# A change to a kernel

A Trainium2 kernel in raw Bass. Each change is traced through the code before it is run; then its result is given, and at the end why.

## The inputs

From the reference program:

~~~python
kernel_name = 'mk_decoder_postln_d2_seqx_r8_3a38f2'
~~~

The reference program's inputs, by name, type and shape:

~~~text
x: float32 [16, 64, 512]
ctx_4096: float32 [16, 64, 512]
mask_1x1xSxS2_ff0: float32 [1, 1, 64, 64]
L0_attn_wq: float32 [4096, 512]
L0_attn_wk: float32 [1024, 512]
L0_attn_wv: float32 [1024, 512]
L0_attn_wo: float32 [512, 4096]
L0_xattn_Wq: float32 [512, 64]
L0_xattn_Wkv: float32 [1024, 64]
L0_xattn_Wout: float32 [64, 512]
L0_xattn_b_out: float32 [64]
L0_xattn_g: float32 [1, 64, 1]
L0_ffn_gate_q: int32 [1792, 512]
L0_ffn_gate_s: float32 [1792, 4]
L0_ffn_up_q: int32 [1792, 512]
L0_ffn_up_s: float32 [1792, 4]
L0_ffn_down_q: int32 [512, 1792]
L0_ffn_down_s: float32 [512, 14]
L1_attn_w_qkv: float32 [512, 6144]
L1_attn_w_o: float32 [4096, 512]
L1_xattn_q_proj_w: float32 [4096, 512]
L1_xattn_k_proj_w: float32 [1024, 512]
L1_xattn_v_proj_w: float32 [1024, 512]
L1_xattn_o_proj_w: float32 [512, 4096]
L1_xattn_q_norm_w: float32 [128]
L1_xattn_k_norm_w: float32 [128]
L1_ffn_W_base: float32 [512, 512]
L1_ffn_b_base: float32 [512]
L1_ffn_W_gate: float32 [8, 512]
L1_ffn_W_thr: float32 [512]
L1_ffn_b_thr: float32 [1]
L1_ffn_A_w: float32 [8, 16, 512]
L1_ffn_B_w: float32 [8, 512, 16]
~~~

## The kernel

This version passes the check below. Parts that the changes do not touch are left out, as marked.

~~~python
from contextlib import ExitStack
import concourse.bass as bass
from concourse import mybir
F32 = mybir.dt.float32
F32R = mybir.dt.float32r
I32 = mybir.dt.int32
ALU = mybir.AluOpType
ACT = mybir.ActivationFunctionType
AX_X = mybir.AxisListType.X
P = 128
B, S, DM = 16, 64, 512
TOK = B * S
NT = TOK // P
KT = DM // P
NKV, G, HD = 8, 4, 128
HALF = TOK // 2
EPS = 1e-5
# ... lines 18 to 31 left out
def units(rms):
    q = [("q", g, n) for n in range(2) for g in range(G)]
    if rms:
        return [("kv", 0, n) for n in range(4)] + q
    return [("k", 0, 0), ("k", 0, 1)] + q + [("v", 0, 0), ("v", 0, 1)]
def events(text):
    out = []
    for word in text.split():
        age = word.count("-")
        word = word.rstrip("-")
        out.append((word[:2], int(word[2:]), age))
# ... lines 43 to 55 stand in the diff
    return [e for e in ev if attend or not e[2]]
def later(events, kinds, by):
    out, held = [], []
    for e in events:
# ... lines 60 to 68 left out
def program(nc, a):
    with ExitStack() as ctx:
# ... lines 71 to 74 left out
        X = keep("X", [P, NT * DM])
# ... lines 76 to 85 left out
        onecol = keep("onecol", [P, 16])
        banks = ctx.enter_context(nc.psum_tensor("banks", [P, 8 * 512], F32))
        pb = [banks[:, i * 512:(i + 1) * 512] for i in range(8)]
# ... lines 89 to 91 left out
        with ExitStack() as sa:
            def sb(name, shape, dt=F32):
                return sa.enter_context(nc.sbuf_tensor(name, shape, dt))
# ... lines 95 to 98 left out
            kst = sb("kst", [P, NT, HD])
            sq = sb("sq", [P, 8, 2 * S])
# ... lines 101 to 103 left out
            vh = sb("vh", [P, NT, HD], F32R)
            vl = sb("vl", [P, NT, HD], F32R)
# ... lines 106 to 109 left out
            vst = sb("vst", [P, NT, HD])
# ... lines 111 to 115 left out
            junk = sb("junk", [P, HD])
            kss = sb("kss", [P, NT])
            kms = sb("kms", [P, NT])
            rk = sb("rk", [P, NT])
            qms = sb("qms", [P, 4, 8])
# ... lines 121 to 126 stand in the diff
            x_wraw = sb("x_wraw", [P, 2, XW])
            x_wh = sb("x_wh", [P, 2, XW], F32R)
            x_wl = sb("x_wl", [P, 2, XW], F32R)
# ... lines 130 to 165 left out
            def sb(name, shape, dt=F32):
                return sf.enter_context(nc.sbuf_tensor(name, shape, dt))
# ... lines 168 to 177 left out
        with ExitStack() as sg:
            def sb(name, shape, dt=F32):
                return sg.enter_context(nc.sbuf_tensor(name, shape, dt))
# ... lines 181 to 196 left out
            g_ws = sb("g_ws", [P, 2, NT])
            g_wr = sb("g_wr", [P, NT])
# ... lines 199 to 205 stand in the diff
            (w_hi, w_lo), (x_hi, x_lo) = w, x
            nc.tensor.matmul(out, w_hi, x_hi, start=start, stop=False)
            nc.tensor.matmul(out, w_hi, x_lo, start=False, stop=False)
            return nc.tensor.matmul(out, w_lo, x_hi, start=False, stop=stop)
        def xtile(t):
            return X[:, t * DM:(t + 1) * DM] if isinstance(t, int) else X[:, bass.ds(t * DM, DM)]
        const_in = sem("const_in")
# ... lines 213 to 227 left out
        LN_NORMS = {"attn0": 0, "xattn0": 1, "ffn0": 2, "attn1": 3, "xattn1": 4, "ffn1": 5}
# ... lines 229 to 236 left out
            w_hi=48, w_ready=48,
            vt_done=16, v_hi=16, v_ready=16,
# ... lines 239 to 245 stand in the diff
        ld_b = sem("ld_b")
        xs = {n: sem("x_" + n) for n in (
            "w0", "w1", "w2", "wneg", "wsp", "wos", "woc", "u", "u_out", "bm", "bc", "zero", "cin", "ctin0", "ctin1", "xhi", "xsp", "chi",
            "csp", "k", "kneg", "kexp", "kt", "ekt", "g", "gt", "m", "krz", "mr", "q", "qmax", "qsub", "qexp",
            "qsum", "qrec", "qn", "qt", "qcp", "out", "oc", "osq", "var", "sd", "rd", "y", "r", "xcp")}
        fs = {n: sem("f_" + n) for n in (
# ... lines 252 to 258 stand in the diff
        def dve_norm_stats(dve, name, t, src):
            n = 8 * LN_NORMS[name]
# ... lines 261 to 264 left out
            nc.vector.tensor_scalar(var_eps[:, t:t + 1], mv[:, t, 1:2], EPS, None, ALU.add).then_inc(ln_stat, 1)
# ... lines 266 to 270 left out
        def dve_normalise(dve, name, t, src, dst):
            dve.wait_ge(ln_rstd, 8 * LN_NORMS[name] + t + 1)
            nc.vector.tensor_scalar(dst, src, mv[:, t, 0:1], rstd[:, t:t + 1],
                                    ALU.subtract, ALU.mult).then_inc(ln_done, 1)
# ... lines 275 to 292 left out
        class Stage:
            def __init__(self, name, index, rms, before, w_in, w_out, bias_in, per_head_bias, scale):
                self.name, self.index, self.rms, self.before = name, index, rms, before
                self.w_in, self.w_out, self.bias_in = w_in, w_out, bias_in
                self.per_head_bias, self.scale = per_head_bias, scale
                self.units = units(rms)
                self.k_c, self.v_c, self.q_c = (0, 1, 2) if rms else (0, 5, 1)
            def unit_read(self, i, u):
                if u < 0:
                    i, u = i - 1, u + 12
                if self.rms:
# ... lines 304 to 308 left out
            def last_unit_of(self, c):
                if self.rms and c < 2:
# ... lines 311 to 314 left out
            def need(self, eng, name, n):
                if isinstance(n, int) and n <= 0:
                    return
                eng.wait_ge(*self.at(name, n))
        stages = [
            Stage("attn0", 0, False, None, a["a0_in"], a["a0_out"], a["causal"], False, HD ** -0.5),
            Stage("attn1", 1, False, "ffn0", a["a1_in"], a["a1_out"], a["alibi"], True, HD ** -0.5),
# ... lines 322 to 325 left out
        def spread_rows(col):
            return col.rearrange("p (c o) -> p c o", o=1).to_broadcast([P, 8, S])
# ... lines 328 to 336 left out
        def sp_attention(sp, st):
# ... lines 338 to 354 left out
            if st.before:
                sp.wait_ge(*stage_end(st.before))
            if st.name == "attn0":
# ... lines 358 to 363 left out
                sp.dma_start(ident[:, :], a["ident"]).then_inc(const_in, 16)
            if not st.per_head_bias:
                sp.dma_start(bias[:, 0, :], st.bias_in).then_inc(ld_b, 16)
# ... lines 367 to 372 stand in the diff
                sp.dma_start(X[:, :].rearrange("p (t d) -> p t d", t=NT), a["x"]).then_inc(x_in, 16)
            load_bias(0)
            st.need(sp, "w_ready", 5)
            load_w(0, 5, 4)
            def step(i, more):
                if more:
# ... lines 379 to 384 left out
                for c in range(4):
                    if more:
# ... lines 387 to 390 left out
                if more:
# ... lines 392 to 395 left out
            with sp.Fori(1, NKV - 1) as i:
                step(i, True)
            step(NKV - 1, False)
        def pe_attention(pe, st):
            def unit(i, u):
# ... lines 401 to 414 left out
                else:
                    for m in range(2):
                        t = 2 * n + m
                        for k in range(KT):
                            last = mm3(bank[:, 2 * m * HD:2 * (m + 1) * HD],
# ... lines 420 to 422 left out
            def scores(i, pair):
                wait(pe, *st.unit_read(i, (7 if st.rms else 5) + 4 * (pair // 2)))
                if st.rms:
                    st.need(pe, "kt_ready", 2 * i + 2)
                st.need(pe, "s_out", 4 * i + pair)
                for c in range(2):
                    for m in range(4):
                        col = pair * 2 * P + m * S
                        last = nc.tensor.matmul(pb[2][:, (4 * c + m) * S:(4 * c + m + 1) * S],
                                                q_sb[:, 4 * (pair % 2) + m, c * P:(c + 1) * P], k_sb[:, col:col + S],
# ... lines 433 to 446 stand in the diff
                    st.need(pe, "ss_out", 4 * i)
                else:
# ... lines 449 to 452 left out
            def transpose_v(i, n):
                if st.name == "attn0" and isinstance(i, int) and i == 0 and n == 0:
                    pe.wait_ge(const_in, 16)
# ... lines 456 to 481 left out
            def project_out(i, t, tail):
                st.need(pe, "o_ready", 8 * i + 2 * (t // 2) + 2)
                st.need(pe, "x_added", 8 * i + t - 1 if tail and t else 8 * i + t)
                if tail and t == 1:
                    st.need(pe, *(("ss_out", 32) if st.rms else ("v_ready", 16)))
# ... lines 487 to 494 left out
            def run(i, events, tail=False):
                for kind, n, age in events:
                    j = i - age
                    if kind == "U_":
# ... lines 499 to 505 stand in the diff
                    elif kind == "VT":
                        transpose_v(j, n)
# ... lines 508 to 512 left out
                        project_out(j, n, tail and age == 1)
            if st.name != "attn0":
                pe.wait_ge(const_set, 2)
# ... lines 516 to 521 stand in the diff
                run(i, schedule(st.rms, True, True))
            run(NKV - 1, schedule(st.rms, "last", True))
            for kind, t, age in schedule(st.rms, False, True):
                run(NKV, [(kind, t, age)], True)
# ... lines 526 to 529 left out
                if kind == "WO" and t >= 2 and st.name != "attn0":
                    pe_transpose_tile(pe, st.name, t - 2, pb[t % 2], st.unit_read(NKV, -1))
# ... lines 532 to 535 left out
            if st.name != "attn0":
                pe_transpose_tile(pe, st.name, NT - 2, pb[0], st.unit_read(NKV, -1))
# ... lines 538 to 540 left out
            if st.name != "attn0":
                pe_transpose_tile(pe, st.name, NT - 1, pb[1], st.unit_read(NKV, -1))
        def act_attention(act, st):
            def unit(i, u):
# ... lines 545 to 550 left out
                        nc.scalar.activation(junk[:, :], kst[:, 2 * n + m, :], ACT.Square,
                                             accum_out=kss[:, 2 * n + m:2 * n + m + 1]).then_inc(A["k_ss"], 1)
                    return
# ... lines 554 to 560 stand in the diff
                    nc.scalar.activation(q_sb[:, :, g * S:(g + 1) * S], bank[:, :].rearrange("p (c s) -> p c s", c=8),
                                         ACT.Copy).then_inc(A["q_free" if st.rms else "proj_free"], 1)
                else:
# ... lines 564 to 566 left out
            def k_scale(i, n):
                st.need(act, "kt_done", 2 * i + n + 1)
                st.need(act, "kf_ready", 1)
# ... lines 570 to 578 left out
            def run(i, events):
                for kind, n, age in events:
# ... lines 581 to 598 left out
                    elif kind == "WS":
                        if n == 0:
                            st.need(act, "wo_done", 8 * j)
                        act.wait_ge(ld_o[n], 16 * (NKV * st.index + j + 1))
                        nc.scalar.activation(woh[:, n, :], raw[:, n, :], ACT.Copy).then_inc(A["wo_hi"], 1)
            if st.before:
                act.wait_ge(*stage_end(st.before))
            run(0, later(schedule(st.rms, True, False), ("SC",), 2))
            run(1, later(schedule(st.rms, True, True), ("SC",), 2))
            with act.Fori(2, NKV - 1) as i:
                run(i, later(schedule(st.rms, True, True), ("SC",), 2))
            run(NKV - 1, later(schedule(st.rms, "last", True), ("SC",), 2))
            for kind, t, age in schedule(st.rms, False, True):
                run(NKV, [(kind, t, age)])
# ... lines 613 to 628 left out
        def dve_attention(dve, st):
# ... lines 630 to 638 left out
            def k_mean_square(i, n):
                st.need(dve, "k_ss", 8 * i + 2 * n + 2)
                nc.vector.tensor_scalar(kms[:, 2 * n:2 * n + 2], kss[:, 2 * n:2 * n + 2], 1.0 / HD, EPS,
                                        ALU.mult, ALU.add).then_inc(A["k_ms"], 1)
            def k_normalise(i, n):
                st.need(dve, "k_rs", 4 * i + n + 1)
                for m in range(2):
                    t = 2 * n + m
                    last = nc.vector.tensor_scalar(kst[:, t, :], kst[:, t, :], rk[:, t:t + 1], None, ALU.mult)
                last.then_inc(A["k_nrm"], 1)
            def v_low(i, n):
# ... lines 650 to 662 stand in the diff
                st.need(dve, "sc_done", 4 * i + pair + 1)
                st.need(dve, "t_done", 4 * (i - 1) + pair + 1)
                if st.per_head_bias:
# ... lines 666 to 668 left out
                if st.rms:
                    st.need(dve, "q_rs", 4 * i + 2 * (pair // 2) + 2)
                    nc.vector.tensor_tensor(rows, pb[2][:, :].rearrange("p (c s) -> p c s", c=8),
                                            spread_rows(rq[:, pair, :]), ALU.mult).then_inc(A["s_out"], 1)
                    st.need(dve, "s_out", 4 * i + pair + 1)
                    nc.vector.tensor_tensor(by_row(sc_sb, pair), by_row(sc_sb, pair), b, ALU.add).then_inc(A["s_msk"], 1)
                    st.need(dve, "s_msk", 4 * i + pair + 1)
                else:
                    for c in range(2):
                        last = nc.vector.scalar_tensor_tensor(
                            sc_sb[:, pair, 4 * c:4 * c + 4, :],
                            pb[2][:, c * 4 * S:(c + 1) * 4 * S].rearrange("p (t s) -> p t s", t=4), st.scale, b[:, c],
                            ALU.mult, ALU.add)
                    last.then_inc(A["s_out"], 1)
                    st.need(dve, "s_out", 4 * i + pair + 1)
                nc.vector.tensor_reduce(smax[:, pair, :], rows, AX_X, ALU.max).then_inc(A["s_max"], 1)
                st.need(dve, "s_max", 4 * i + pair + 1)
                nc.vector.tensor_tensor(rows, rows, spread_rows(smax[:, pair, :]), ALU.subtract).then_inc(A["s_sub"], 1)
            def sums(i, pair):
                st.need(dve, "exp_done", 4 * i + pair + 1)
                nc.vector.tensor_reduce(ssum[:, pair, :], sc_sb[:, pair, :, :], AX_X, ALU.add).then_inc(A["s_sum"], 1)
                st.need(dve, "s_sum", 4 * i + pair + 1)
                nc.vector.reciprocal(rs[:, pair, :], ssum[:, pair, :]).then_inc(A["s_rec"], 1)
            def run(i, events):
                for kind, n, age in events:
                    j = i - age
                    if kind == "U_":
                        unit(j, n)
                        if st.rms and 1 <= n < 5:
                            k_mean_square(j, n - 1)
                        if st.rms and 2 <= n < 6:
                            k_normalise(j, n - 2)
# ... lines 701 to 706 stand in the diff
                    elif kind == "SU":
                        sums(j, n)
# ... lines 709 to 719 left out
                    elif kind == "WO":
                        st.need(dve, "wo_done", 8 * j + n + 1)
                        bank = wo_bank(n, isinstance(i, int) and i == NKV and age == 1)
                        nc.vector.tensor_tensor(xtile(n), bank[:, :], xtile(n), ALU.add).then_inc(A["x_added"], 1)
# ... lines 724 to 727 left out
            def order(project, attend):
                both = []
                for e in schedule(st.rms, project, attend):
# ... lines 731 to 734 left out
            if st.before:
                dve.wait_ge(*stage_end(st.before))
# ... lines 737 to 743 stand in the diff
            run(0, order(True, False))
            if not st.before:
                dve.wait_ge(x_in, 16)
            run(1, order(True, True))
            with dve.Fori(2, NKV - 1) as i:
                run(i, order(True, True))
            run(NKV - 1, order("last", True))
            for kind, t, age in order(False, True):
                run(NKV, [(kind, t, age)])
# ... lines 753 to 756 left out
                if kind == "WO":
                    st.need(dve, "x_added", 56 + t + 1)
                    dve_norm_stats(dve, st.name, t, xtile(t))
                    if t >= 1:
                        dve_normalise(dve, st.name, t - 1, xtile(t - 1), xtile(t - 1))
# ... lines 762 to 765 left out
            dve_normalise(dve, st.name, NT - 1, xtile(NT - 1), xtile(NT - 1))
# ... lines 767 to 775 left out
        def pool_attention(pool, st):
            def split_chunk(i, c):
                slot = c if c < 5 else 4
                pool.wait_ge(ld_w[c], 16 * (NKV * st.index + i + 1))
                st.need(pool, "proj_done", 12 * (i - 1) + st.last_unit_of(c) + 1)
                src = raw[:, slot, :]
                hi, lo = (w[:, c].rearrange("p k n -> p (k n)") for w in (wh, wl))
                carry_waits(pool, pool_passed)
                nc.gpsimd.tensor_scalar(hi, src, 1.0, 0.0, ALU.mult, ALU.add).then_inc(A["w_hi"], 1)
                st.need(pool, "w_hi", 6 * i + c + 1)
                nc.gpsimd.tensor_tensor(lo, src, f32(hi), ALU.subtract).then_inc(A["w_ready"], 1)
            def split_v(i, n):
                st.need(pool, "kv_free", 4 * i + 2 * n + 2)
                st.need(pool, "pv_done", 4 * (i - 1) + 2 * n + 2)
                hi, lo, src = vh[:, 4 * n:4 * n + 4, :], vl[:, 4 * n:4 * n + 4, :], vst[:, 4 * n:4 * n + 4, :]
                carry_waits(pool, pool_passed)
                nc.gpsimd.tensor_scalar(hi, src, 1.0, 0.0, ALU.mult, ALU.add).then_inc(A["v_hi"], 1)
                st.need(pool, "v_hi", 2 * i + n + 1)
                nc.gpsimd.tensor_tensor(lo, src, f32(hi), ALU.subtract).then_inc(A["v_ready"], 1)
            def normalise(i, pair):
                st.need(pool, "s_rec", 4 * i + pair + 1)
                rows = sc_sb[:, pair, :, :]
                nc.gpsimd.tensor_tensor(rows, rows, spread_rows(rs[:, pair, :]), ALU.mult).then_inc(A["p_ready"], 1)
            def k_root(i, n):
                st.need(pool, "k_ms", 4 * i + n + 1)
                nc.gpsimd.tensor_tensor(rk[:, 2 * n:2 * n + 2], kms[:, 2 * n:2 * n + 2], mhalf[:, 0:2],
                                        ALU.pow).then_inc(A["k_rs"], 1)
            def q_root(i, j):
                n, c = j // 2, j % 2
                st.need(pool, "ss_out", 4 * i + j + 1)
                nc.gpsimd.tensor_tensor(rq[:, 2 * n:2 * n + 2, 4 * c:4 * c + 4], qms[:, 2 * n:2 * n + 2, 4 * c:4 * c + 4],
                                        mhalf[:, 0:8].rearrange("p (a m) -> p a m", a=2), ALU.pow).then_inc(A["q_rs"], 1)
# ... lines 808 to 836 stand in the diff
                    if before:
                        normalise(i - 1, 2)
                        normalise(i - 1, 3)
                    if more:
                        split_chunk(i + 1, 0)
                    normalise(i, 0)
                    if more:
                        split_chunk(i + 1, 1)
                    normalise(i, 1)
                    if more:
                        for c in range(2, 6):
                            split_chunk(i + 1, c)
            if st.before:
                pool.wait_ge(*stage_end(st.before))
            for c in range(2):
                split_chunk(0, c)
            if not st.before:
                pool.wait_ge(x0_ready, 4)
            for c in range(2, 6):
                split_chunk(0, c)
            step(0, False, True)
# ... lines 858 to 863 stand in the diff
                pool_split_ffn1(pool, 0)
                pool_split_ffn1(pool, 1)
# ... lines 866 to 907 left out
        X_PE = x_order("QT0' K3' KT2' M1'' Q3' KT3' QT1' OUT1'' KT4' XT''' QT2' KT5' Q0 QT3' KT6' VAR'' K0 KT7' "
                     "QT4' Q1 G0' Q2 QT5' M0' KT0 K1 QT6' G1' QT7' KT1 K2 OUT0' ")
        X_DVE = x_order("qs0' kn0' qm1' kz'' qs1' y''' m0'' kn1' sm0' bn''' qm2' kn2' xn''' qs2' sm1' kn3' m1'' "
                     "qm3' qs3' sm2' sm3' xl''' qm0 ")
        X_ACT = x_order("gt1'' qe1' kc1' qc7'' ke4' ke5' qe2' qc0' kc2' ke6' ke7' ch xhi kc3' qe3' qc1' kc4' "
                     "xh''' qc2' kc5' sq'' qc3' kc6' ln'' qc4' oc'' kc7' rd'' gt0' ke0 ke1 qc5' qe0 qc6' ke2 "
                     "kc0 ke3 ")
        X_POOL = x_order("xl2 cl en4' en5' en6' en7' r'' en0 rs'' en1 en2 cp'' en3 ")
        def x_run(eng, order, event, after=None):
# ... lines 917 to 1038 left out
        def act_xattn_setup(act, part):
# ... lines 1040 to 1054 left out
            nc.scalar.activation(x_xh[:, :], xtile(0), ACT.Copy).then_inc(xs["xhi"], 1)
        def act_xattn(act):
            act.wait_ge(xs["bc"], 1)
            def event(kind, u, q):
# ... lines 1059 to 1063 left out
                elif kind == "xhi" and not (isinstance(q, int) and q == 0):
                    wait(act, xs["q"], 8 * q)
                    nc.scalar.activation(x_xh[:, :], xtile(q), ACT.Copy).then_inc(xs["xhi"], 1)
# ... lines 1067 to 1118 left out
        def dve_xattn_setup(dve, part):
            if part == 0:
                dve.wait_ge(xs["w1"], 32)
                nc.vector.tensor_reduce(x_wos[:, :], x_wo[:, :, :], AX_X, ALU.add).then_inc(xs["wos"], 1)
                nc.vector.memset(x_eps[:, :], EPS)
                dve.wait_ge(xs["wos"], 1)
                nc.vector.scalar_tensor_tensor(
                    x_woc[:, :, :], x_wos[:, :].rearrange("p (k o) -> p k o", o=1).to_broadcast([P, 4, S]), -1.0 / S,
                    x_wo[:, :, :], ALU.mult, ALU.add).then_inc(xs["woc"], 1)
# ... lines 1128 to 1130 left out
        def dve_xattn(dve):
            def event(kind, u, q):
                pair = slice(2 * (u % 2), 2 * (u % 2) + 2)
                heads = x_e[:, pair, :].rearrange("p b (h d) -> p (b h) d", h=XH)
                if kind == "kn":
                    wait(dve, xs["k"], 8 * q + 2 * u + 2)
                    wait(dve, xs["kexp"], 8 * (q - 1) + 2 * u + 2)
                    nc.vector.tensor_reduce(x_knm[:, 2 * u:2 * u + 2], x_k2, AX_X, ALU.min).then_inc(xs["kneg"], 1)
                elif kind == "qm":
                    wait(dve, xs["q"], 8 * q + 2 * u + 2)
                    nc.vector.tensor_reduce(x_qmx[:, u % 2, :], x_q2, AX_X, ALU.max).then_inc(xs["qmax"], 1)
# ... lines 1142 to 1147 left out
                elif kind == "sm":
                    wait(dve, xs["qexp"], 4 * q + u + 1)
                    nc.vector.tensor_reduce(x_qs[:, u % 2, :], heads, AX_X, ALU.add).then_inc(xs["qsum"], 1)
# ... lines 1151 to 1170 left out
                elif kind == "y":
# ... lines 1172 to 1174 left out
                    nc.vector.scalar_tensor_tensor(x_y[:, :], x_oc[:, :], x_bg[:, 1:2], x_rd[:, :], ALU.mult,
                                                   ALU.mult).then_inc(xs["y"], 1)
                elif kind == "bn":
# ... lines 1178 to 1183 left out
                    nc.vector.tensor_scalar(var_eps[:, 0:1], mv[:, 0, 1:2], EPS, None, ALU.add).then_inc(ln_stat, 1)
                elif kind == "xn":
# ... lines 1186 to 1188 left out
                    nc.vector.tensor_scalar(x_xn[:, :], x_r[:, :], mv[:, 0, 0:1], rstd[:, 0:1],
                                            ALU.subtract, ALU.mult).then_inc(ln_done, 1)
# ... lines 1191 to 1209 left out
        def input_low(pool, q):
            wait(pool, xs["xhi"], q + 1)
            nc.gpsimd.tensor_tensor(x_xl[:, :], xtile(q), f32(x_xh[:, :]), ALU.subtract).then_inc(xs["xsp"], 1)
        def pool_xattn(pool):
            pool.wait_ge(*stage_end("attn0"))
            nc.gpsimd.memset(x_m[:, :, :, :], 0.0).then_inc(xs["zero"], 1)
            def event(kind, u, q):
# ... lines 1217 to 1221 left out
                elif kind == "en":
                    wait(pool, xs["qrec"], 4 * q + s + 1)
                    wait(pool, xs["qt"], 8 * q + u - 3)
                    nc.gpsimd.tensor_tensor(
# ... lines 1226 to 1228 left out
                        ALU.mult).then_inc(xs["qn"], 1)
                elif kind == "r":
                    wait(pool, xs["y"], q + 1)
                    wait(pool, ln_done, 8 + q)
                    nc.gpsimd.tensor_tensor(x_r[:, :], x_y[:, :], xtile(q), ALU.add).then_inc(xs["r"], 1)
# ... lines 1234 to 1236 left out
                elif kind == "cp":
                    wait(pool, ln_done, 8 + q + 1)
                    carry_waits(pool, pool_passed)
                    nc.gpsimd.tensor_copy(xtile(q), x_xn[:, :]).then_inc(xs["xcp"], 1)
# ... lines 1241 to 1245 left out
        def sp_ffn0(sp):
            def load(i):
                for c in range(3):
                    wait(sp, fs["dq"], 3 * (i - 1) + c + 1)
                    q, s = a["f_q"], a["f_s"]
                    if isinstance(i, int):
                        q, s = q[i, c], s[i:i + 1, c].to_broadcast([P, 1024])
                    else:
                        q = q[bass.ds(i, 1), c].rearrange("o p n -> p (o n)")
                        s = s[bass.ds(i, 1), c].to_broadcast([P, 1024])
# ... lines 1256 to 1269 left out
        def pe_ffn0(pe, first_half):
# ... lines 1271 to 1282 left out
            def down(i, tiles):
                for t in tiles:
                    wait(pe, fs["w"], 3 * i + 3)
                    wait(pe, fs["i"], 4 * i + (2 if t < 4 else 4))
                    wait(pe, fs["add"], 8 * i + t - 1)
# ... lines 1288 to 1316 left out
        def act_ffn0(act):
# ... lines 1318 to 1327 left out
            def step(i, before, more):
# ... lines 1329 to 1331 left out
                if before:
# ... lines 1333 to 1335 left out
                if more:
# ... lines 1337 to 1340 left out
                if more:
# ... lines 1342 to 1348 left out
        def dequantise(dve, i, c):
            wait(dve, fs[f"in{c}"], 32 * (i + 1))
            wait(dve, fs["w"], 3 * (i - 1) + c + 1)
            nc.vector.tensor_tensor(f_w[:, c, :], f_q[:, c, :], f_s[:, c, :], ALU.mult).then_inc(fs["dq"], 1)
        def dve_ffn0(dve):
            def hidden(i, u):
                wait(dve, fs["sg"], 4 * i + u + 1)
                wait(dve, fs["i"], 4 * i + u - 1)
                nc.vector.tensor_tensor(f_it[:, u % 2, :], pb[2 + u % 2][:, :], f_sg[:, u % 2, :],
                                        ALU.mult).then_inc(fs["it"], 1)
            def add(i, t):
                wait(dve, fs["dn"], 8 * i + t + 1)
                wait(dve, fs["add"], 8 * (i - 1) + t + 1 if t < 4 else 8 * i + 4)
                nc.vector.tensor_tensor(xtile(t), pb[4 + t % 2][:, :], xtile(t), ALU.add).then_inc(fs["add"], 1)
            def step(i, before, more):
                hidden(i, 0)
                hidden(i, 1)
                if before:
                    for t in range(4, NT):
                        add(i - 1, t)
                hidden(i, 2)
                if more:
                    dequantise(dve, i + 1, 0)
                hidden(i, 3)
                if not more:
                    return
                for t in range(4):
                    add(i, t)
# ... lines 1377 to 1384 left out
            for t in range(NT):
                add(NF - 1, t)
                wait(dve, fs["add"], 8 * (NF - 1) + t + 1)
                dve_norm_stats(dve, "ffn0", t, xtile(t))
                if t >= 1:
                    dve_normalise(dve, "ffn0", t - 1, xtile(t - 1), xtile(t - 1))
                if t >= 5:
                    dve_transpose_tile(dve, "ffn0", t - 5, pb[(t - 5) % 2])
            dve_normalise(dve, "ffn0", NT - 1, xtile(NT - 1), xtile(NT - 1))
# ... lines 1394 to 1399 left out
        def pool_ffn0(pool):
# ... lines 1401 to 1406 left out
            def split_context(h):
                pool.wait_ge(fs["cin"], 16 * (h + 1))
                for m in range(2):
                    k = 2 * h + m
                    carry_waits(pool, pool_passed)
                    nc.gpsimd.tensor_scalar(cTh[:, k, :], f_c[:, m, :], 1.0, 0.0, ALU.mult,
                                            ALU.add).then_inc(fs["chi"], 1)
# ... lines 1414 to 1416 left out
            def step(i, before, more):
                low_hidden(i, 0)
                low_hidden(i, 1)
                if before:
                    low_weight(pool, i, 2)
                low_hidden(i, 2)
                if more:
                    low_weight(pool, i + 1, 0)
                low_hidden(i, 3)
                if more:
# ... lines 1427 to 1445 left out
        def sp_ffn1(sp):
# ... lines 1447 to 1451 left out
            sp.wait_ge(A["wo_ready"], 96)
            sp.dma_start(g_bb[:, :], a["g_bbase"].to_broadcast([P, DM])).then_inc(gs["in3"], 16)
# ... lines 1454 to 1462 stand in the diff
            nc.gpsimd.tensor_scalar(g_h[:, cols], g_raw[:, cols], 1.0, 0.0, ALU.mult, ALU.add).then_inc(gs["hi"], 1)
            pool.wait_ge(gs["hi"], n + 1)
            nc.gpsimd.tensor_tensor(g_l[:, cols], g_raw[:, cols], f32(g_h[:, cols]),
                                    ALU.subtract).then_inc(gs["w"], 1)
        def pool_ffn1(pool):
            pool.wait_ge(gs["in3"], 32)
            for t in range(NT):
                pool.wait_ge(xt_done, 24 + t + 1)
                nc.gpsimd.tensor_tensor(xtile(t), xtile(t), g_bb[:, :], ALU.add).then_inc(gs["xb"], 1)
            for t in range(NT):
                pool_norm_root(pool, "ffn1", t)
        def dve_ffn1(dve):
# ... lines 1475 to 1479 left out
            def spread(per_tile, n):
                return per_tile.rearrange("p (t o) -> p t o", o=1).to_broadcast([P, NT, n])
            def route():
                link(nc.vector.tensor_reduce(g_mx[:, :], g_lg[:, :, 0:E_], AX_X, ALU.max))
                dve.wait_ge(gs["in3"], 32)
                nc.vector.tensor_scalar(g_e[:, :, E_:E_ + 2], g_lg[:, :, E_:E_ + 2], g_bt[:, 0:1], -1.0,
                                        ALU.add, ALU.mult)
# ... lines 1487 to 1489 left out
                nc.vector.tensor_scalar(g_sum[:, 1, :], g_e[:, :, E_], 1.0, None, ALU.add)
                link(nc.vector.tensor_reduce(g_sum[:, 0, :], g_e[:, :, 0:E_], AX_X, ALU.add))
                link(nc.vector.reciprocal(g_rec[:, :, :], g_sum[:, :, :]))
                link(nc.vector.tensor_tensor(g_ad[:, :, :], g_e[:, :, 0:E_], spread(g_rec[:, 0, :], E_), ALU.mult))
                link(nc.vector.scalar_tensor_tensor(g_w[:, :, :], spread(g_rec[:, 1, :], E_), -0.125,
                                                    g_ad[:, :, :], ALU.mult, ALU.add))
                link(nc.vector.tensor_scalar(g_w[:, :, :], g_w[:, :, :], 0.0, None, ALU.max))
                link(nc.vector.tensor_reduce(g_ws[:, 0, :], g_w[:, :, :], AX_X, ALU.add))
                link(nc.vector.tensor_scalar(g_ws[:, 1, :], g_ws[:, 0, :], 0.0, None, ALU.is_equal))
                link(nc.vector.tensor_tensor(g_ws[:, 0, :], g_ws[:, 0, :], g_ws[:, 1, :], ALU.add))
                link(nc.vector.reciprocal(g_wr[:, :], g_ws[:, 0, :]))
                link(nc.vector.tensor_tensor(g_wn[:, :, :], g_w[:, :, :], spread(g_wr[:, :], E_), ALU.mult))
            def weigh(n):
                rows = slice(4 * n, 4 * n + 4)
                dve.wait_ge(gs["hd"], 4 * n + 4)
                nc.vector.scalar_tensor_tensor(
                    g_z[:, rows, :].rearrange("p t (e r) -> p (t e) r", e=E_),
                    g_hid[:, rows, :].rearrange("p t (e r) -> p (t e) r", e=E_), 2.0,
                    g_wn[:, rows, :].rearrange("p t (e o) -> p (t e) o", o=1).to_broadcast([P, 4 * E_, R_]),
                    ALU.mult, ALU.mult).then_inc(gs["z"], 1)
# ... lines 1510 to 1513 left out
            def finish(t):
                dve.wait_ge(gs["p2"], t + 1)
                dve.wait_ge(gs["xb"], t + 1)
# ... lines 1517 to 1525 stand in the diff
            route()
            weigh(0)
# ... lines 1528 to 1536 left out
        def dve_logits(dve, t):
            dve.wait_ge(gs["p1"], t + 1)
            nc.vector.tensor_copy(g_lg[:, t, :], GATE[t % 2][:, E_ * R_:GC]
                                  ).then_inc(gs["ev"], 1)
        def act_hidden(act, t):
            act.wait_ge(gs["ev"], t + 1)
# ... lines 1543 to 1564 left out
            def transpose(n):
                pe.wait_ge(gs["z"], n + 1)
                for m in range(4):
                    last = nc.tensor.transpose(pb[6 + n][:, m * P:(m + 1) * P], g_z[:, 4 * n + m, :], ident[:, :])
                last.then_inc(gs["zt"], 1)
# ... lines 1570 to 1640 left out
        def _(pool):
            nc.gpsimd.memset(mhalf[:, :], -0.5).then_inc(const_set, 1)
            nc.gpsimd.memset(onecol[:, :], 1.0).then_inc(const_set, 1)
# ... lines 1644 to 1650 left out
def kernel(**inputs):
    import numpy as np
    import concourse.bacc as bacc
    from concourse.bass_utils import run_bass_kernel_spmd
    v = {k: np.asarray(x) for k, x in inputs.items()}
    def col(w):
        return w.T.reshape(-1, P, w.shape[0]).transpose(1, 0, 2)
    def chunks(wq, wk, wv, order):
        q = col(wq).reshape(P, KT, NKV, G, HD).transpose(2, 3, 0, 1, 4)
        k = col(wk).reshape(P, KT, NKV, 1, HD).transpose(2, 3, 0, 1, 4)
        w = col(wv).reshape(P, KT, NKV, 1, HD).transpose(2, 3, 0, 1, 4)
        parts = {"q": q, "k": k, "v": w}
        return np.concatenate([parts[o] for o in order], axis=1).reshape(NKV, 6, P, KT * HD)
    def outs(wo):
        return wo.T.reshape(NKV, G, HD, DM)
# ... lines 1666 to 1668 left out
    nq = NKV * G * HD
    wqkv = v["L1_attn_w_qkv"].T
    wkv = v["L0_xattn_Wkv"]
    twice = lambda w: np.concatenate([w, w], axis=0)
# ... lines 1673 to 1675 left out
    gu = np.stack([gq, uq]).transpose(3, 4, 2, 0, 1, 5).reshape(NF, 2, P, 1024)
    dq = v["L0_ffn_down_q"].T.reshape(NF, 1, 2, P, DM).transpose(0, 1, 3, 2, 4).reshape(NF, 1, P, 1024)
    f_q = np.concatenate([gu, dq], axis=1)
    sc = lambda s: s.T.reshape(KT, NF, 2, P)
    gus = np.stack([sc(v["L0_ffn_gate_s"]), sc(v["L0_ffn_up_s"])]).transpose(2, 3, 0, 1, 4).reshape(NF, 2, 1024)
    ds = v["L0_ffn_down_s"].T.reshape(NF, 1, 1024)
    f_s = np.concatenate([gus, ds], axis=1)
    pos = np.arange(S)
    rel = np.tile(pos[:, None] - pos[None, :], (2, 1))
    causal = np.where(rel >= 0, 0.0, NEG).astype(np.float32)
    slopes = ((2.0 ** (-8.0 / (NKV * G))) ** np.arange(1, NKV * G + 1, dtype=np.float32)).astype(np.float32)
    root = np.sqrt(np.maximum(rel, 0).astype(np.float32))
    alibi = np.where(rel[None] >= 0, -slopes[:, None, None] * root[None], np.float32(NEG)).astype(np.float32)
    alibi = alibi.reshape(NKV, G, P, S).transpose(0, 2, 1, 3).reshape(NKV, P, G * S)
    blk = np.kron(np.eye(2), np.full((S, S), 1.0 / S)).astype(np.float32)
    gate = np.concatenate([v["L1_ffn_A_w"].reshape(E_ * R_, DM), v["L1_ffn_W_gate"], v["L1_ffn_W_thr"][None],
                           np.zeros((1, DM), np.float32)], axis=0)
    up = v["L1_ffn_B_w"].transpose(0, 2, 1).reshape(E_ * R_, DM)
    data = {
# ... lines 1695 to 1697 left out
        "ctxT": cT,
        "ctxT_pair": cT.reshape(P, KT, NT, 2, S).transpose(2, 3, 0, 1, 4).reshape(NT, 2, P, KT * S),
        "ident": np.eye(P, dtype=np.float32),
# ... lines 1701 to 1706 stand in the diff
        "a1_in": chunks(wqkv[:nq], wqkv[nq:nq + NKV * HD], wqkv[nq + NKV * HD:], "kqv"),
        "a1_out": outs(v["L1_attn_w_o"].T),
        "a2_in": chunks(v["L1_xattn_q_proj_w"], v["L1_xattn_k_proj_w"], v["L1_xattn_v_proj_w"], "kvq"),
        "a2_out": outs(v["L1_xattn_o_proj_w"]),
        "x_wqk": np.stack([twice(v["L0_xattn_Wq"].T), twice(wkv[:XW].T)], axis=1),
        "x_wv": wkv[XW:].reshape(4, P, S).transpose(1, 0, 2),
        "x_wo": v["L0_xattn_Wout"].T.reshape(4, P, S).transpose(1, 0, 2),
        "x_bg": np.stack([np.tile(v["L0_xattn_b_out"], 2), np.tile(v["L0_xattn_g"].reshape(S), 2)], axis=1),
# ... lines 1715 to 1724 left out
    for name, x in data.items():
        x = np.ascontiguousarray(x)
# ... lines 1727 to 1732 left out
~~~

## The check

Each version is built for the chip and then run in the instruction-level simulator with its race detector on. The run must end, and the outputs must be finite and agree with the reference within bounds. A version can fail by a data race, a semaphore race, a deadlock, NaN or inf, wrong values, a read of memory that it has not written, or a refusal by the build. The simulator fills memory that was never written with NaN and refuses most reads of bytes that still belong to an earlier tile.

## Change 1, to the kernel above

~~~diff
--- before.py
+++ after.py
@@ -43,13 +43,16 @@
     return out
 def schedule(rms, project, attend):
     if rms:
-        ev = events("U_0 U_1 PT0- WS0- WS1- U_2 PV0- PT1- WS2- WS3- U_3 WO0- PV1- U_4 KT0 PT2- WO1- U_5 KT1 PV2- WO2- SQ0 "
-                    "U_6 PT3- U_7 WO3- SQ1 PV3- SC0 WO4- SC1 U_8 U_9 WO5- SQ2 U_10 U_11 WO6- SQ3 SC2 WO7- SC3")
+        ev = events("U_0 SS3- U_1 SC2- PT0- WS0- WS1- U_2 SC3- PV0- PT1- WS2- WS3- U_3 WO0- PV1- U_4 KT0 WO1- U_5 SQ0 KT1 PT2- "
+                    "U_6 SS0 PV2- WO2- U_7 SQ1 PT3- WO3- PV3- SS1 WO4- SC0 WO5- SC1 U_8 U_9 SQ2 WO6- SS2 U_10 U_11 SQ3 WO7-")
     else:
         ev = events("U_0 VT1- U_1 PT0- WS0- WS1- U_2 PV0- PT1- WS2- WS3- U_3 WO0- PV1- U_4 PT2- WO1- U_5 PV2- WO2- SC0 "
                     "PT3- WO3- SC1 U_6 PV3- WO4- U_7 WO5- U_8 WO6- U_9 WO7- SC2 U_10 SC3 U_11 VT0")
     if not project:
-        return events("WO6-- " + ("" if rms else "VT1- ") + "PT0- WO7-- WS0- WS1- PV0- PT1- WS2- WS3- PV1- PT2- WO0- WO1- "
+        if rms:
+            return events("WO6-- SS3- PT0- PV0- SC2- WO7-- WS0- WS1- SC3- PT1- WS2- WS3- PV1- WO0- WO1- PT2- PV2- WO2- "
+                          "PT3- WO3- PV3- WO4- WO5- WO6- WO7-")
+        return events("WO6-- VT1- PT0- WO7-- WS0- WS1- PV0- PT1- WS2- WS3- PV1- PT2- WO0- WO1- "
                       "PV2- WO2- PT3- WO3- PV3- WO4- WO5- WO6- WO7-")
     if project == "last":
         return [e for e in ev if e[0] != "WO" or e[1] < 6]
@@ -121,6 +124,10 @@
             rq = sb("rq", [P, 4, 8])
             norm_w = sb("norm_w", [P, 2])
             kfac = sb("kfac", [P, 1])
+            fold = sb("fold", [P, P + 4])
+            sq_turned = sb("sq_turned", [P, 32, 32])
+            sq_part = sb("sq_part", [P, 2, 32])
+            sq_pick = sb("sq_pick", [P, 8, 4])
         with ExitStack() as sx:
             def sb(name, shape, dt=F32):
                 return sx.enter_context(nc.sbuf_tensor(name, shape, dt))
@@ -199,7 +206,7 @@
             g_z = sb("g_z", [P, NT, P])
             g_zh = sb("g_zh", [P, NT, P], F32R)
             g_zl = sb("g_zl", [P, NT, P], F32R)
-            g_o = sb("g_o", [P, 4, DM])
+            g_o = sb("g_o", [P, NT, DM])
         def f32(ap):
             return ap.bitcast(F32)
         def mm3(out, w, x, start, stop):
@@ -239,7 +246,7 @@
         )
         A = {n: sem(n) for n in names}
         for n in ("q_sq", "k_ss", "k_ms", "k_rs", "k_nrm", "kt_done", "kt_ready", "kv_free", "q_free", "ss_done", "ss_out",
-                  "q_rs", "s_msk", "kf_ready"):
+                  "q_rs", "s_msk", "kf_ready", "sq_turn", "sq_sum", "sq_own"):
             A[n] = sem(n)
         ld_w = [sem(f"ld_w{c}") for c in range(6)]
         ld_o = [sem(f"ld_o{c}") for c in range(4)]
@@ -252,7 +259,7 @@
             "in0", "in1", "in2", "dq", "whi", "w", "gu", "sg", "it", "ihi", "i", "dn", "add", "cin", "chi", "c")}
         gs = {n: sem("g_" + n) for n in (
             "in0", "in1", "in2", "in3", "hi", "w", "p1", "ev", "hd", "ch", "exp", "z", "zt", "zhi", "zr", "p2", "res", "xb",
-            "out0", "out1", "out2", "out3")}
+            "out")}
         def stage_end(name):
             return {"attn0": (A["x_added"], 64), "xattn0": (xs["xcp"], 8), "ffn0": (fs["add"], NF * NT),
                     "attn1": (A["x_added"], 128), "xattn1": (A["x_added"], 192)}[name]
@@ -367,6 +374,7 @@
                 sp.dma_start(bias[:, 1, :], st.bias_in).then_inc(ld_b, 16)
             if st.rms:
                 sp.dma_start(norm_w[:, :], a["norm_w"]).then_inc(const_in, 16)
+                sp.dma_start(fold[:, :], a["fold"]).then_inc(const_in, 16)
             for c in range(2 if st.name == "attn0" else 0, 5):
                 load_w(0, c, c)
             if st.name == "attn0":
@@ -433,14 +441,13 @@
                                                 start=True, stop=True)
                 last.then_inc(A["sc_done"], 1)
             def square_sums(i, j):
-                st.need(pe, "q_sq", 8 * i + 2 * j + 2)
+                st.need(pe, "sq_sum", 4 * i + j + 1)
                 if j == 0:
                     st.need(pe, "kt_ready", 2 * i + 2)
                 else:
                     st.need(pe, "ss_out", 4 * i + j)
-                for m in range(8):
-                    last = nc.tensor.matmul(pb[3][:, m:m + 1], sq[:, m, :], onecol[:, 0:1], start=True, stop=True)
-                last.then_inc(A["ss_done"], 1)
+                nc.tensor.matmul(pb[3][:, 0:32], fold[:, 0:P], sq_part[:, j % 2, :], start=True,
+                                 stop=True).then_inc(A["ss_done"], 1)
             def transpose_k(i, n):
                 st.need(pe, "k_nrm", 4 * i + 2 * n + 2)
                 if n == 0:
@@ -499,7 +506,7 @@
                         unit(j, n)
                     elif kind == "SC":
                         scores(j, n)
-                    elif kind == "SQ":
+                    elif kind == "SS":
                         square_sums(j, n)
                     elif kind == "KT":
                         transpose_k(j, n)
@@ -516,6 +523,7 @@
                 pe.wait_ge(xt_ready, 8 * (2 if st.name == "attn1" else 3))
             if st.rms:
                 pe.wait_ge(fs["c"], 4)
+                pe.wait_ge(const_in, 16 * 3)
             run(0, schedule(st.rms, True, False))
             run(1, schedule(st.rms, True, True))
             with pe.Fori(2, NKV - 1) as i:
@@ -554,7 +562,7 @@
                 st.need(act, "proj_done", 12 * i + u + 1)
                 bank = pb[u % 2]
                 if st.rms:
-                    st.need(act, "ss_done", 4 * i + 2 * n + g // 2)
+                    st.need(act, "sq_turn", 4 * i + 2 * n + g // 2)
                     nc.scalar.activation(sq[:, :, g % 2 * S:(g % 2 + 1) * S],
                                          bank[:, :].rearrange("p (c s) -> p c s", c=8), ACT.Square).then_inc(A["q_sq"], 1)
                 if kind == "q":
@@ -650,13 +658,25 @@
                 st.need(dve, "v_hi", 2 * i + n + 1)
                 nc.vector.tensor_tensor(vl[:, 4 * n:4 * n + 4, :], pb[3][:, :].rearrange("p (t d) -> p t d", t=4),
                                         f32(vh[:, 4 * n:4 * n + 4, :]), ALU.subtract).then_inc(A["v_ready"], 1)
+            def q_square_sums(i, j):
+                st.need(dve, "sq_sum", 4 * i + j)
+                st.need(dve, "q_sq", 8 * i + 2 * j + 2)
+                nc.vector.transpose(sq_turned[:, :, :].rearrange("p n d -> p (n d)"),
+                                    sq[:, :, :].rearrange("p m s -> p (m s)")).then_inc(A["sq_turn"], 1)
+                st.need(dve, "ss_done", 4 * i + j - 1)
+                st.need(dve, "sq_turn", 4 * i + j + 1)
+                nc.vector.tensor_reduce(sq_part[:, j % 2, :], sq_turned[:, :, :], AX_X, ALU.add).then_inc(A["sq_sum"], 1)
             def q_mean_square(i, j):
                 n, c = j // 2, j % 2
                 st.need(dve, "ss_done", 4 * i + j + 1)
+                own = fold[:, P:P + 4].rearrange("p (o b) -> p o b", o=1).to_broadcast([P, 8, 4])
+                nc.vector.scalar_tensor_tensor(sq_pick[:, :, :], pb[3][:, 0:32].rearrange("p (m b) -> p m b", m=8), EPS,
+                                               own, ALU.add, ALU.mult).then_inc(A["sq_own"], 1)
                 st.need(dve, "q_rs", 4 * (i - 1) + j + 1)
-                nc.vector.tensor_scalar(qms[:, 2 * n:2 * n + 2, 4 * c:4 * c + 4],
-                                        pb[3][:, 0:8].rearrange("p (a m) -> p a m", a=2), 1.0 / HD, EPS,
-                                        ALU.mult, ALU.add).then_inc(A["ss_out"], 1)
+                st.need(dve, "sq_own", 4 * i + j + 1)
+                nc.vector.tensor_reduce(qms[:, 2 * n:2 * n + 2, 4 * c:4 * c + 4],
+                                        sq_pick[:, :, :].rearrange("p (a m) b -> p a m b", a=2), AX_X,
+                                        ALU.add).then_inc(A["ss_out"], 1)
             def scores(i, pair):
                 rows = sc_sb[:, pair, :, :]
                 b = bias[:, :, :].rearrange("p c (o s) -> p c o s", o=1).to_broadcast([P, 2, 4, S])
@@ -701,6 +721,8 @@
                     elif kind == "VT":
                         v_low(j, n)
                     elif kind == "SQ":
+                        q_square_sums(j, n)
+                    elif kind == "SS":
                         q_mean_square(j, n)
                     elif kind == "SC":
                         scores(j, n)
@@ -737,7 +759,7 @@
             else:
                 dve.wait_ge(const_in, 16)
             if st.rms:
-                dve.wait_ge(const_in, 16 * 2)
+                dve.wait_ge(const_in, 16 * 3)
                 nc.vector.scalar_tensor_tensor(kfac[:, :], norm_w[:, 0:1], HD ** -0.5, norm_w[:, 1:2],
                                                ALU.mult, ALU.mult).then_inc(A["kf_ready"], 1)
                 dve.wait_ge(A["kf_ready"], 1)
@@ -808,29 +830,31 @@
             def step(i, before, more):
                 if st.rms:
                     if before:
-                        normalise(i - 1, 2)
+                        q_root(i - 1, 3)
                     k_root(i, 0)
                     k_root(i, 1)
                     if before:
+                        normalise(i - 1, 2)
+                    k_root(i, 2)
+                    if before:
                         normalise(i - 1, 3)
-                    k_root(i, 2)
                     k_root(i, 3)
                     if more:
                         split_chunk(i + 1, 0)
                         split_chunk(i + 1, 1)
                     split_v(i, 0)
                     q_root(i, 0)
+                    split_v(i, 1)
+                    if more:
+                        split_chunk(i + 1, 2)
                     q_root(i, 1)
-                    split_v(i, 1)
+                    if more:
+                        split_chunk(i + 1, 3)
                     normalise(i, 0)
                     if more:
-                        split_chunk(i + 1, 2)
+                        split_chunk(i + 1, 4)
                     normalise(i, 1)
                     q_root(i, 2)
-                    if more:
-                        split_chunk(i + 1, 3)
-                        split_chunk(i + 1, 4)
-                    q_root(i, 3)
                     if more:
                         split_chunk(i + 1, 5)
                 else:
@@ -858,6 +882,8 @@
             with pool.Fori(1, NKV - 1) as i:
                 step(i, True, True)
             step(NKV - 1, True, False)
+            if st.rms:
+                q_root(NKV - 1, 3)
             normalise(NKV - 1, 2)
             normalise(NKV - 1, 3)
             if st.name == "xattn1":
@@ -1454,9 +1480,8 @@
             sp.dma_start(g_bt[:, :], a["g_bthr"].to_broadcast([P, 1])).then_inc(gs["in3"], 16)
             for t in range(NT):
                 sp.wait_ge(ln_done, 8 * LN_NORMS["ffn1"] + t + 1)
-                sp.dma_start(a["out"][t * P:(t + 1) * P, :], g_o[:, t % 4, :]).then_inc(gs[f"out{t % 4}"], 16)
-            for h in range(4):
-                sp.wait_ge(gs[f"out{h}"], 16 * (NT // 4))
+                sp.dma_start(a["out"][t * P:(t + 1) * P, :], g_o[:, t, :]).then_inc(gs["out"], 16)
+            sp.wait_ge(gs["out"], 16 * NT)
         def pool_split_ffn1(pool, n):
             cols = G_PARTS[n]
             pool.wait_ge(gs["in0"] if n == 0 else gs["in1"] if n == 1 else gs["in2"], 16)
@@ -1517,9 +1542,7 @@
                 link(nc.vector.tensor_tensor(xtile(t), pb[t][:, :], xtile(t), ALU.add))
                 dve_norm_stats(dve, "ffn1", t, xtile(t))
             def emit(t):
-                if t >= 4:
-                    dve.wait_ge(gs[f"out{t % 4}"], 16 * (t // 4))
-                dve_normalise(dve, "ffn1", t, xtile(t), g_o[:, t % 4, :])
+                dve_normalise(dve, "ffn1", t, xtile(t), g_o[:, t, :])
             for t in range(4, NT):
                 dve_logits(dve, t)
             dve.wait_ge(gs["ev"], NT)
@@ -1701,6 +1724,7 @@
         "own_half": np.kron(np.eye(2), np.ones((S, 1))).astype(np.float32),
         "causal": causal, "alibi": alibi,
         "mask": twice(v["mask_1x1xSxS2_ff0"].reshape(S, S)),
+        "fold": np.hstack([np.tile(np.eye(32), (4, 4)) / HD, np.kron(np.eye(4), np.ones((32, 1)))]).astype(np.float32),
         "norm_w": np.stack([v["L1_xattn_q_norm_w"], v["L1_xattn_k_norm_w"]], axis=1),
         "a0_in": chunks(v["L0_attn_wq"], v["L0_attn_wk"], v["L0_attn_wv"], "kqv"),
         "a0_out": outs(v["L0_attn_wo"]),
~~~

### Trace

1. Hunks in order.
- `schedule`: the rms event string gains `SS0..SS3`; `SC2-`, `SC3-` and `SS3-` now carry age 1; the rms tail gets its own string.
- Buffers: `fold`, `sq_turned`, `sq_part`, `sq_pick` are added in `sa`; `g_o` becomes `[P, NT, DM]`.
- Semaphores: `sq_turn`, `sq_sum`, `sq_own` are added; `out0..out3` become `out`.
- SP: one more `const_in` DMA.
- PE: `square_sums` becomes one matmul into `pb[3][:, 0:32]`; kind `SS`; a `const_in` wait for 48.
- ACT: the `sq` reuse wait moves from `ss_done` to `sq_turn`.
- DVE: `q_square_sums` is new; `q_mean_square` is rewritten; dispatch for `SQ` and `SS`; wait 48.
- Pool: `step` is reordered and a final `q_root(NKV - 1, 3)` is added.
- ffn1 output: a single semaphore and no slot reuse.
- Data: the `fold` array.

2. Is the arithmetic of the new sum right? `sq` is 8 × 128 = 1024 columns, so 32 blocks of 32. The Vector transpose works on independent 32×32 blocks, so reducing the last axis gives `sq_part[32a+i, cb]` = sum over partitions of quadrant a of column 32·cb+i. `np.tile(np.eye(32), (4, 4)) / HD` sums the four quadrants and gives the mean in row p for column 32·cb + p%32. `np.kron(np.eye(4), np.ones((32, 1)))` keeps b = p//32 of cb = 4m+b, which is column 128m+p. EPS is added before the 0/1 mask, so it survives once. The values equal the earlier ones.

3. Are the new operands legal and ordered? The matmul reads F32 SBUF with N = 32 and writes one bank. `scalar_tensor_tensor` has a single PSUM tensor. `sq_turned` is rewritten after `sq_sum >= 4i+j`, the previous reduce. `sq_part[:, j % 2]` is rewritten after `ss_done >= 4i+j-1`, the matmul two earlier. The DVE reads its own results behind `sq_turn` and `sq_own`. ACT rewrites `sq` after `sq_turn`: g = 2, n = 0 needs 4i+1, the transpose of j = 0. All close.

4. `const_in`: `ident`, `norm_w` and `fold` make 48, and PE and DVE both wait `16 * 3`. The full total means that all three landed. Who writes `fold` before its first read: this DMA, closed by those waits.

5. `gs["out"]`: eight DMAs of 16 and a wait for `16 * NT`, the full total. Each `g_o[:, t, :]` is written once, so the removed reuse wait protected slots that no longer recur. Semaphores: three fewer, three more.

6. Does `q_sb` still hold half 1 when `SC2-` and `SC3-` read it in the next head? ACT overwrites it at u = 4, after `proj_done` for U_4. PE has SC2- after U_1 and SC3- after U_2, both ahead of U_4, and matmuls complete in program order on TensorE (the Trainium skill, "TensorE: Matmul & The Clock Gate"). It closes there.

7. Does anything block the aged chain at the head's start? DVE `SC2-` needs `q_rs` 4(i-1)+4, given by `q_root(i - 1, 3)`, now first in `step`. That needs `ss_out` 4(i-1)+4 from DVE `SS3-` after U_0, and PE issues its `SS3-` after U_0. Fine. The place of `SU` events in `order` is in lines left out, so whether `normalise(i - 1, 2)` ahead of `k_root(i, 2)` always finds its sums is left unjudged.

8. Pool's middle part, with i = 0 by hand (`step(0, False, True)`, more true). The order is: k_root 0 to 3, `split_chunk(1, 0)`, `split_chunk(1, 1)`, `split_v(0, 0)`, `q_root(0, 0)`, `split_v(0, 1)`, `split_chunk(1, 2)`, `q_root(0, 1)`, `split_chunk(1, 3)`, `normalise(0, 0)`.
What does `split_chunk(1, 2)` wait for? `st.need(pool, "proj_done", 12 * (i - 1) + st.last_unit_of(c) + 1)`. Chunk 2 is q with g = 0, since `q_c` is 2 and the data order is `"kvq"`. `units(True)` puts four kv units at 0 to 3, then q with n outer and g inner: g = 0 sits at u = 4 and u = 8. `wh[:, c]` has no second slot, so the last reader of chunk 2 is unit 8. The body of `last_unit_of` for c >= 2 is left out, but its name and the unit list give 8. The wait is therefore `proj_done >= 9`.

9. Can PE reach U_8 before `q_root(0, 1)`? The new string reads `U_7 SQ1 PT3- WO3- PV3- SS1 WO4- SC0 WO5- SC1 U_8`. For head 0 the aged events drop out, leaving `U_7`, `SS1`, `SC0`, `SC1`, `U_8` on PE, whose `SQ` is no longer dispatched.
- PE `scores(0, 1)` waits `st.need(pe, "s_out", 4 * i + pair)`, so `s_out >= 1`.
- `s_out` reaches 1 only in DVE `scores(0, 0)`, whose rms branch first runs `st.need(dve, "q_rs", 4 * i + 2 * (pair // 2) + 2)`, so `q_rs >= 2`.
- `q_rs` reaches 2 only at pool's `q_root(0, 1)`.
- Pool's `q_root(0, 1)` stands behind `split_chunk(1, 2)`, which waits for `proj_done >= 9`.
- PE has completed only units 0 to 7 (`proj_done` 8) and issues U_8 after `scores(0, 1)`.

10. Could the circle be broken by another engine or by reordering? This is raw code with one instruction stream per engine, and a wait holds the instructions behind it on that stream. `schedule` is used directly by PE, so `later` does not move U_8. In the earlier order, both `q_root(i, 0)` and `q_root(i, 1)`, and also `normalise(i, 0)`, came before `split_chunk(i + 1, 2)`, so the cycle did not exist. A stage offset added by `at` would shift `proj_done` alike on both sides. A middle trip, i = 3, repeats it: pool wants unit 8 of head 3, PE wants `s_out` 13, DVE wants `q_rs` 14, and pool has given 13. The last head has `more` false, but is never reached.

11. Remaining places. In the tail, `WO1-` waits `ss_out` 32 for rms, and `SS3-` precedes it on PE and DVE. SBUF growth in `sa` is 528 + 4096 + 256 + 128 = 5008 bytes per partition; the total cannot be formed from the printed lines.

12. Weighing: the new sums, masks and output semaphore hold up. The pool reorder puts a weight split that needs U_8 ahead of the root that SC0 and SC1 need, while PE holds U_8 behind SC1. This four-way wait is met on every schedule in the first head of xattn1, before any output is written. The forecast is a hang, with the unseen body of `last_unit_of` as the remaining doubt.

Verdict before the run: it deadlocks (chance of passing: 5 in 100).

### Result

The version deadlocked.

~~~text
DeadlockException: Deadlock detected!
simulate(): machine quiescent with 44 timeline(s) still parked — deadlock:
  core 0 I-12296: parked on SemWait { wait: SyncWait { sync_type: semaphore, id: 155, ant_name: Some("q_rs"), wait_mode: sem_ge_imm, wait_value: Some(2), wait_reg: None }, receive_overhead_ns: 7 }
  core 0 I-14147: parked on SemWait { wait: SyncWait { sync_type: semaphore, id: 119, ant_name: Some("proj_done"), wait_mode: sem_ge_imm, wait_value: Some(201), wait_reg: None }, receive_overhead_ns: 8 }
  core 0 I-471: parked on SemWait { wait: SyncWait { sync_type: semaphore, id: 140, ant_name: Some("w_ready"), wait_mode: sem_ge_imm, wait_value: Some(105), wait_reg: None }, receive_overhead_ns: 0 }
  core 0 I-6102: parked on SemWait { wait: SyncWait { sync_type: semaphore, id: 122, ant_name: Some("s_out"), wait_mode: sem_ge_imm, wait_value: Some(65), wait_reg: None }, receive_overhead_ns: 29 }
[cut]
~~~

## Trying a fix

Steps 8 to 10 found it. With 96 `proj_done` per stage, `proj_done` 201 is 192 + 9, Pool's `split_chunk(1, 2)`; `s_out` 65 is 64 + 1, PE's `scores(0, 1)`; `q_rs` 2 is DVE's `scores(0, 0)`. `w_ready` 105 wants that same chunk. The message is cut.

~~~diff
--- before.py
+++ after.py
@@ -846,7 +846,7 @@
                     q_root(i, 0)
                     split_v(i, 1)
+                    q_root(i, 1)
                     if more:
                         split_chunk(i + 1, 2)
-                    q_root(i, 1)
                     if more:
                         split_chunk(i + 1, 3)
~~~

`q_root(i, 1)` now needs only SS1, which PE issues before SC0 and U_8, so `q_rs` 4i+2 arrives and releases both scores, then U_8 and chunk 2. `split_v(i, 1)` needs PV3-, ahead of SS1. Chunks 3 to 5 have no pending root before their units. Counts and space stay unchanged. The risk is a hidden fault in the unseen `order`, chiefly sums feeding `normalise(i - 1, 2)` before `k_root(i, 2)`. Chance of passing: 88 in 100.

The patched version passed the check.

The run confirms that the circle is gone and shows no second fault; the patched version was not run on a chip. The patch cures the fault: Pool makes the second root before the split that needs `U_8`, and no wait is added. It gives up only the placing of that split ahead of the root. The sums, the mask and the output semaphore passed together; no run tested one of them alone.

## Why change 1 failed

The rule is in the code: each engine takes its own stream in order, and a wait holds what follows it. Before the change both roots and `normalise(i, 0)` stood ahead of `split_chunk(i + 1, 2)`, so Pool had nothing left to give that `U_8` needed. A chip would hang as well; the Trainium skill ("Debugging Trainium Hangs") lists an unsatisfiable set of semaphore waits as a cause. Not run on a chip.

The trace in hindsight. The forecast was right. Step 9 decided it, with the unit that step 8 names.

One false count, in step 12: "This four-way wait". The circle has three members: Pool, PE and DVE. The other printed wait, on `w_ready`, is a consequence.

Step 8 rested on the left-out body of `last_unit_of`; the printed `proj_done` value settles that doubt. Step 7 left open whether `normalise(i - 1, 2)` ahead of `k_root(i, 2)` finds its sums, and step 11 left the space total open. The failing run does not settle the first. The patched version keeps those lines and the new buffers and passes, which settles both for this check.

To carry over. When work on one in-order engine is reordered, follow each moved wait round the other engines: a split that waits for the last reader of a weight chunk must not precede a result that the reader's own engine needs before reaching that reader.
